# Graph layer: edge aggregation, linear residual, and softmax-weighted eight-expert feed-forward

A Trainium2 kernel in raw Bass, and a series of changes to it. Each change is traced through the code, then its result is given.

The kernel sorts 100000 edges by source block, then gathers normalised rows by indirect DMA and sums them with one-hot matmuls into `PN` or `PL`, which the vector engine adds into `accf`. The 49 blocks of 128 rows are handled in 14 groups: per group a linear layer is added to `xt`, followed by layer norm, a softmax router and eight experts of three matmul layers. Each fp32 hidden activation of an expert is split into an fp16 high part, written by the scalar engine, and an fp16 low part, formed by the vector engine as the ReLU result minus the high part; `PASSES` then runs three matmul passes. The tensor, scalar and vector engines each walk one loop over `x` (group `g`, expert `e`), with the next group's preparation and the remaining edge pairs threaded between the expert steps. All order between engines comes from counted semaphore waits.

## The inputs

The reference program's inputs, by name, type and shape:

~~~text
x: float32 [6250, 256]
src: int32 [100000]
dst: int32 [100000]
L0_gnn_W1: float32 [256, 512]
L0_gnn_b1: float32 [512]
L0_gnn_W2: float32 [512, 256]
L0_gnn_b2: float32 [256]
L0_ffn_Wr: float32 [256, 8]
L0_ffn_br: float32 [8]
L0_ffn_W1: float32 [8, 256, 256]
L0_ffn_b1: float32 [8, 256]
L0_ffn_g1: float32 [8, 256]
L0_ffn_be1: float32 [8, 256]
L0_ffn_m1: float32 [8, 256]
L0_ffn_v1: float32 [8, 256]
L0_ffn_W2: float32 [8, 256, 256]
L0_ffn_b2: float32 [8, 256]
L0_ffn_g2: float32 [8, 256]
L0_ffn_be2: float32 [8, 256]
L0_ffn_m2: float32 [8, 256]
L0_ffn_v2: float32 [8, 256]
L0_ffn_Wo: float32 [8, 256, 256]
L0_ffn_bo: float32 [8, 256]
~~~

## The kernel

This version passes the check below. Parts that the changes do not touch are left out, as marked.

~~~python
from contextlib import ExitStack
import concourse.bass as bass
from concourse import mybir
F32 = mybir.dt.float32
F16 = mybir.dt.float16
I32 = mybir.dt.int32
ALU = mybir.AluOpType
ACT = mybir.ActivationFunctionType
AX = mybir.AxisListType
ENG = mybir.EngineType
P = 128
N = 6250
D = 256
KD = D // P
HID = 512
KH = HID // P
E_EDGES = 100000
EX = 8
BINS = -(-N // P)
LAST = N - (BINS - 1) * P
NPAD = BINS * P
EP, EF = 125, 800
SW = 1024
NBLK = SW // P
TILES = -(-E_EDGES // P)
BOUND = TILES + BINS - 1
GT = 4
GS = [1, 2, 3, 3] + [GT] * 10
G = len(GS)
FIRST = [sum(GS[:g]) for g in range(G + 1)]
NENT = BOUND
NPAIR = NENT // 2
HE = NENT // 2
EPC = 10
CHUNKS = NENT // EPC
RW = 12
assert FIRST[G] == BINS and NENT % 2 == 0 and NENT == EPC * CHUNKS
SLOTS = 18
RING = SLOTS // 2
TK_SLOT = (SLOTS * D - NENT) // D
RE = (NENT - SLOTS) // 2
def need(bins):
    return BOUND * bins // BINS
def pairs_for(g):
    return -(-need(FIRST[g + 1]) // 2)
def entry_plan():
    done = PRO_PAIRS
    plan = []
    for g in range(G):
        for e in range(EX):
            goal, left = (pairs_for(g + 1), 4 - e) if e < 4 and g + 1 < G else \
                (pairs_for(g + 2), EX + 4 - e) if e >= 4 and g + 2 < G else (done, 1)
            n = -(-max(goal - done, 0) // left)
            places = [[] for _ in range(5)]
# ... lines 55 to 60 left out
    plan = [[[next(order) for _ in place] for place in step] for step in plan]
    assert done == NPAIR and len(flat) == NPAIR - PRO_PAIRS
    return plan
def halves_of(x):
    return 2 if GS[x // EX] > 2 else 1
def bank_users(plan):
    users = [("E", p) for p in range(PRO_PAIRS)]
    for x, places in enumerate(plan + [[[]] * 5]):
        for at in range(5):
            if at == 2 and x:
                users.append(("L", x - 1, 0))
            if at == 4 and x and halves_of(x - 1) == 2:
                users.append(("L", x - 1, 1))
            users += [("E", p) for p in places[at]]
    return users
BITS = 13
MASK = (1 << BITS) - 1
KEYBASE = 0x20000000
PADKEY = KEYBASE | (MASK << BITS) | MASK
EPS_LN = 1e-5
EPS_BN = 1e-3
WS = 64.0
BN_NAMES = ["b1", "g1", "be1", "m1", "v1", "b2", "g2", "be2", "m2", "v2"]
def build(nc, x, src, dst, gW1, gb1, gW2, gb2, Wr, br, bn, W1, W2, Wo, bo, out):
    xn_dram = nc.dram_tensor("xn_hilo", (NPAD, 2 * D), F16, kind="Internal").ap()
    xb_dram = nc.dram_tensor("x_plus_bias", (NPAD, D), F32, kind="Internal").ap()
    with ExitStack() as ctx:
        def sb(name, shape, dt):
            return ctx.enter_context(nc.sbuf_tensor(name, shape, dt))
        def ps(name, shape, dt=F32):
            return ctx.enter_context(nc.psum_tensor(name, shape, dt))
        def sem(name):
            return ctx.enter_context(nc.semaphore(name))
# ... lines 94 to 117 left out
        yT = sb("yT", [P, 2, 2, KD, GT * P], F16)
        zz = sb("zz", [P, 2, 2, GT * P], F32)
        h1 = sb("h1", [P, 2, 2, KD, GT * P], F16)
        h2 = sb("h2", [P, 2, 2, KD, GT * P], F16)
        stat = sb("stat", [P, GT, 6], F32)
        mv = sb("mv", [P, GT, 2], F32)
# ... lines 124 to 168 left out
        b1c = sb("b1c", [P, KH], F32)
        wst = h2[:].rearrange("p q a k n -> p (q a k n)").bitcast(F32).rearrange(
            "p (s k n) -> p s k n", s=4, k=KD)
        nst = onehot[:].rearrange("p e n -> p (e n)")[:, 0:4 * 2 * D].rearrange("p (s d) -> p s d", s=4)
        dsg = hs[:].rearrange("p a d -> p (a d)")[:, 0:7 * P].rearrange("p (j q) -> p j q", q=P)
        keyf = [zz[:, i].rearrange("p h n -> p (h n)") for i in range(2)]
        keyi = [k.bitcast(I32) for k in keyf]
        edges = h1[:].rearrange("p a b k n -> p (a b k n)").bitcast(I32)[:, 0:2 * EF].rearrange("p (s n) -> p s n", s=2)
        srcf = wsp[2][:].rearrange("p e k h d -> p (e k h d)").bitcast(F32)[:, 0:EF]
        cbi = nst[:, 0, 0:2 * (BINS + 1)].bitcast(I32)
# ... lines 179 to 187 left out
        srcs = yt32[:, 1024:1024 + NENT]
        h132 = h1[:].rearrange("p a b k n -> p (a b k n)").bitcast(F32)
        Pm = [h132[:, i * NENT:i * NENT + 2 * RE] for i in range(2)]
        PmA = junk[:].bitcast(F32)[:, 0:NBLK * SLOTS]
# ... lines 192 to 196 left out
        PA = ps("PA", [P, 2, 512])
        PB = ps("PB", [P, 2, 512])
        PT = ps("PT", [P, 2, 512])
        PN = ps("PN", [P, 2, D])
        PL = ps("PL", [P, 2, D])
        SHARED = (PN, PL)
        s = {n: sem(n) for n in (
# ... lines 204 to 210 left out
            "yT_done", "yhi_ready", "ylo_ready", "lg_done", "ex_ready", "w_ready", "wT_done", "wT_sb",
            "bo_done", "bo_added", "l1_done", "l2_done", "l3_done", "z1_ready", "z2_ready", "lo1_ready", "lo2_ready",
            "y3_added", "out0", "out1", "ord_ready", "mem0")}
        wst_in = [sem(f"wst_in{i}") for i in range(4)]
# ... lines 215 to 222 left out
        def loads_upto(g):
            return 16 * sum(GS[i] for i in range(g % 2, g + 1, 2))
        def bias_halves(g):
            return sum(halves_of(EX * i) for i in range(g))
        def all_thirds(x):
            return third[x, halves_of(x) - 1]
        def bank(user):
            return SHARED[place_of[user] % 2]
        turn_at = []
        block = ctx.enter_context(nc.Block())
        NW = 3 * EX + 1
        def piece(n):
            if n == 3 * EX:
                return Wr.rearrange("(k p) e -> p k e", p=P), EX, wrs[:, :, 0, :], wrs[:, :, 1, :]
            l, e = n // EX, n % EX
            w = (W1, W2, Wo)[l]
            return w[e].rearrange("(k p) n -> p k n", p=P), D, wsp[l][:, e, :, 0, :], wsp[l][:, e, :, 1, :]
# ... lines 240 to 258 left out
            def load_weights(pieces):
                for n in pieces:
                    w, width, _, _ = piece(n)
                    if n >= 4:
                        sp.wait_ge(s["whi_ready"], n - 3)
                        sp.wait_ge(s["wlo_ready"], n - 3)
                    sp.dma_start(wst[:, n % 4, :, 0:width], w).then_inc(wst_in[n % 4], 16)
# ... lines 266 to 281 left out
            def load_x(g):
                _, b = nc.values_load_multi_w_load_instructions(
                    ordi[0:1, FIRST[g]:FIRST[g + 1]], engines=[ENG.SP], min_val=0, max_val=BINS - 1,
                    skip_runtime_bounds_check_because=IN_RANGE)
                for i in range(GS[g]):
                    sp.dma_start(xt[:, g % 2, i, :], xb_dram[bass.ds(b[i] * P, P), :]).then_inc(s[f"xt_in{g % 2}"], 16)
            def store(g):
                _, b = nc.values_load_multi_w_load_instructions(
                    ordi[0:1, FIRST[g]:FIRST[g + 1]], engines=[ENG.SP], min_val=0, max_val=BINS - 1,
                    skip_runtime_bounds_check_because=IN_RANGE)
                sp.wait_ge(s["y3_added"], all_thirds(EX * g + EX - 1))
                for i in range(GS[g]):
                    sp.dma_start(out[bass.ds(b[i] * P, P), :], xt[:, g % 2, i, :]).then_inc(s[f"out{g % 2}"], 16)
# ... lines 295 to 304 left out
        def _(pool):
            c = [0]
            def step(ins):
                c[0] += 1
                ins.then_inc(s["consts"], 1)
# ... lines 310 to 331 left out
            split = [0]
            def bias(ins):
                split[0] += 1
                ins.then_inc(s["bo_split"], 1)
                pool.wait_ge(s["bo_split"], split[0])
            high, low = nst[0:3 * EX, 2, 0:D], xst[0:3 * EX, 0, :]
            pool.wait_ge(s["small_in"], 16 * 16)
            bias(pool.tensor_scalar(lowrow[:, 1:2], bcol[0:3 * EX, :], 2 * EX - 0.5, None, ALU.is_gt))
            bias(pool.tensor_scalar(lowrow[:, 0:1], lowrow[:, 1:2], -1.0, 1.0, ALU.mult, ALU.add))
            bias(pool.tensor_copy(high, bosb[:]))
            bias(pool.tensor_tensor(low, bosb[:], high, ALU.subtract))
            bias(pool.tensor_scalar(low, low, lowrow[:, 1:2], None, ALU.mult))
            bias(pool.tensor_scalar(bosb[:], high, lowrow[:, 0:1], None, ALU.mult))
            bias(pool.tensor_tensor(bo3[:], bosb[:], low, ALU.add))
            pool.wait_ge(s["x_summed"], BINS)
            pool.tensor_scalar(nmean[:], sums[:], -1.0 / D, None, ALU.mult).then_inc(s["nmean_ready"], 1)
            def weights_low(pieces):
                for n in pieces:
                    _, width, hi, lo = piece(n)
                    pool.wait_ge(s["whi_ready"], n + 1)
                    pool.tensor_tensor(lo, wst[:, n % 4, :, 0:width], hi, ALU.subtract).then_inc(s["wlo_ready"], 1)
# ... lines 353 to 372 left out
            for k in range(NENT):
                if k == TK_SLOT or k == SLOTS:
                    pool.wait_ge(s["ord_ready"], 1)
                if k >= SLOTS and k % 2 == 0:
                    pool.wait_ge(s["ent_done"], k // 2 - RING + 1)
                pool.indirect_dma_start(gbuf[:, k % SLOTS, :], None, xn_dram,
                                        bass.IndirectOffsetOnAxis(dsti[:, k:k + 1], 0)).then_inc(gat[k % SLOTS], 16)
        @block.scalar
        def _(act):
            act.wait_ge(s["srcf_ready"], 1)
            act.wait_ge(s["consts"], 18)
            for b in range(BINS + 1):
                if b:
                    act.wait_ge(s["counted"], b)
                nc.scalar.activation(junk[0:EP, :], srcf[0:EP, :], ACT.Sign, bias=cntb[0:EP, b:b + 1],
                                     accum_out=cnt[0:EP, b:b + 1]).then_inc(s["counted"], 1)
            act.wait_ge(s["small_in"], 16 * 16)
            for l in range(2):
                nc.scalar.activation(prw[:, l, 0, :], prm[:, 5 * l + 4, :], ACT.Sqrt,
                                     bias=epsbn[0:2 * EX, :]).then_inc(s["bn_sqrt"], 1)
            act.wait_ge(s["x_in"], 16 * 5)
            jk = junk[:, 0:D]
# ... lines 395 to 400 left out
            def weights_high(pieces):
                for n in pieces:
                    _, width, hi, _ = piece(n)
                    act.wait_ge(wst_in[n % 4], 16 * (n // 4 + 1))
                    part = wst[:, n % 4, :, 0:width]
                    nc.scalar.activation(hi, part, ACT.Copy, scale=WS)
                    nc.scalar.activation(part, part, ACT.Copy, scale=WS).then_inc(s["whi_ready"], 1)
            weights_high(range(W_FIRST))
            def prep(ins):
                ins.then_inc(s["prep_act"], 1)
# ... lines 411 to 423 left out
            for t in range(BINS):
                if t:
                    act.wait_ge(s["x_squared"], t)
                else:
                    act.wait_ge(s["x_summed"], BINS)
                nc.scalar.activation(jk, acc[:, t, :], ACT.Square, bias=nmean[:, t:t + 1],
                                     accum_out=sqs[:, t:t + 1]).then_inc(s["x_squared"], 1)
            act.wait_ge(s["x_squared"], BINS)
            nc.scalar.activation(xsd[:], sqs[:], ACT.Sqrt, bias=epsln[:], scale=1.0 / D).then_inc(s["xsd_ready"], 1)
            act.wait_ge(s["xnm_ready"], 1)
            for t in range(BINS):
                act.wait_ge(s["xb_ready"], t + 1)
                nc.scalar.activation(acc[:, t, :], acc[:, t, :], ACT.Identity, bias=xnm[:, t:t + 1],
                                     scale=xrs[:, t:t + 1]).then_inc(s["xn_ready"], 1)
                if t >= 4:
# ... lines 439 to 442 left out
            def rows(g):
                act.wait_ge(s["acc_done"], min(2 * pairs_for(g), NENT))
                _, b = nc.values_load_multi_w_load_instructions(
                    ordi[0:1, FIRST[g]:FIRST[g + 1]], engines=[ENG.Activation], min_val=0, max_val=BINS - 1,
                    skip_runtime_bounds_check_because=IN_RANGE)
                if g:
                    act.wait_ge(s["yT_done"], g)
                for i in range(GS[g]):
                    nc.scalar.activation(hs[:, i, :], accf[:, bass.ds(b[i] * D, D)], ACT.Copy).then_inc(s["hs_ready"], 1)
            def rows_T(g):
                w = GS[g] * P
                act.wait_ge(s["hT_done"], g + 1)
                if g:
                    act.wait_ge(s["lin_done"], g)
                for k in range(KD):
                    nc.scalar.activation(hT[:, k, 0:w], PT[:, k, 0:w], ACT.Copy).then_inc(s["hT_sb"], 1)
            def deviation(g):
                act.wait_ge(s["var_ready"], g + 1)
                nc.scalar.activation(sd[:, 0:GS[g]], mv[:, 0:GS[g], 1], ACT.Sqrt, bias=epsln[:]).then_inc(s["sd_ready"], 1)
            def normalise(g):
                act.wait_ge(s["nmr_ready"], g + 1)
                act.wait_ge(s["hT_done"], g + 1)
                for i in range(GS[g]):
                    nc.scalar.activation(hs[:, i, :], xt[:, g % 2, i, :], ACT.Identity, bias=nmr[:, i:i + 1],
                                         scale=rstd[:, i:i + 1]).then_inc(s["y_ready"], 1)
            def y_high(g):
                w = GS[g] * P
                act.wait_ge(s["yT_done"], g + 1)
                for k in range(KD):
                    nc.scalar.activation(yT[:, g % 2, 0, k, 0:w], PT[:, k, 0:w], ACT.Copy).then_inc(s["yhi_ready"], 1)
            def exps(g):
                act.wait_ge(s["max_ready"], g + 1)
                for i in range(GS[g]):
                    nc.scalar.activation(ew[:, i, :], lg[:, i, :], ACT.Exp, bias=nmx[:, i:i + 1],
                                         accum_out=es[:, i:i + 1]).then_inc(s["ex_ready"], 1)
            def weights_T(g):
                act.wait_ge(s["wT_done"], g + 1)
                nc.scalar.activation(wT[:, 0:GS[g] * P], PT[0:3 * EX, 0, 0:GS[g] * P], ACT.Copy).then_inc(s["wT_sb"], 1)
            def z1(x):
                e, w = x % EX, GS[x // EX] * P
                for h in range(2):
                    act.wait_ge(s["l1_done"], 2 * x + h + 1)
                    if x >= 2:
                        act.wait_ge(s["l2_done"], 2 * x - 2)
                    sc, sh = bns[:, 0, 2 * e + h:2 * e + h + 1], bnt[:, 0, 2 * e + h:2 * e + h + 1]
                    nc.scalar.activation(h1[:, e % 2, 0, h, 0:w], PA[:, h, 0:w], ACT.Relu, bias=sh, scale=sc)
                    nc.scalar.activation(PA[:, h, 0:w], PA[:, h, 0:w], ACT.Relu, bias=sh,
                                         scale=sc).then_inc(s["z1_ready"], 1)
            def z2(x):
                e, w = x % EX, GS[x // EX] * P
                for h in range(2):
                    act.wait_ge(s["l2_done"], 2 * x + h + 1)
                    if x >= 2:
                        act.wait_ge(s["l3_done"], all_thirds(x - 2))
                    sc, sh = bns[:, 1, 2 * e + h:2 * e + h + 1], bnt[:, 1, 2 * e + h:2 * e + h + 1]
                    nc.scalar.activation(h2[:, e % 2, 0, h, 0:w], PB[:, h, 0:w], ACT.Relu, bias=sh, scale=sc)
                    nc.scalar.activation(PB[:, h, 0:w], PB[:, h, 0:w], ACT.Relu, bias=sh,
                                         scale=sc).then_inc(s["z2_ready"], 1)
            act.wait_ge(s["ord_ready"], 1)
            act.wait_ge(s["xnlo_ready"], BINS)
            act.wait_ge(s["wlo_ready"], NW)
            rows(0)
            rows_T(0)
            deviation(0)
            normalise(0)
            y_high(0)
            exps(0)
            z1(0)
            for x in range(EX * G):
                g, e = divmod(x, EX)
                after = g + 1 < G
                if x + 1 < EX * G:
                    z1(x + 1)
                if after:
                    if e == 5:
                        deviation(g + 1)
                    if e == 4:
                        rows_T(g + 1)
                    if e == 6:
                        y_high(g + 1)
                if e == 1:
                    weights_T(g)
                z2(x)
                if after and e == 7:
                    exps(g + 1)
                if after and e == 3:
                    rows(g + 1)
                if after and e == 5:
                    normalise(g + 1)
        @block.vector
        def _(dve):
            V = nc.vector
# ... lines 535 to 550 left out
                def own(ins, wait=True):
                    np_[0] += 1
                    ins.then_inc(s["prep_own"], 1)
                    if wait:
                        dve.wait_ge(s["prep_own"], np_[0])
# ... lines 556 to 567 left out
            def compare(a_lo, a_hi, o_lo, o_hi):
                V.tensor_tensor(o_lo, a_lo, a_hi, ALU.min).then_inc(s["sorted_step"], 1)
                V.tensor_tensor(o_hi, a_hi, a_lo, ALU.max).then_inc(s["sorted_step"], 1)
                cnt_[0] += 2
                dve.wait_ge(s["sorted_step"], cnt_[0])
# ... lines 573 to 586 left out
                def st(ins, wait=True):
                    nS[0] += 1
                    ins.then_inc(s["sched_dve"], 1)
                    if wait:
                        dve.wait_ge(s["sched_dve"], nS[0])
# ... lines 592 to 665 left out
            for level in range(1, 11):
# ... lines 667 to 676 left out
                while d >= 2:
                    if level == 10 and d == 2:
                        last_step(keyf[cur[0]], keyf[1 - cur[0]], 2)
                    else:
# ... lines 681 to 684 left out
            for j in range(1, 8):
                for hf in range(2):
                    dve.wait_ge(s["turned"], 4 * (j - 1) + hf + 1)
                    part = slice(hf * 512, hf * 512 + 512)
                    a = PA[:, hf, :].rearrange("p (b m) -> p b m", m=1 << j)
                    o = keyf[1 - cur[0]][:, part].rearrange("p (b m) -> p b m", m=1 << j)
                    h = 1 << (j - 1)
# ... lines 692 to 711 left out
                dve.wait_ge(s["turned"], 4 * (j - 1) + 3)
                V.tensor_copy(khalf[:], PB[:, 0, :]).then_inc(s["sorted_step"], 1)
                cnt_[0] += 1
                dve.wait_ge(s["sorted_step"], cnt_[0])
                dve.wait_ge(s["turned"], 4 * (j - 1) + 4)
                compare(khalf[:], PB[:, 1, :], o[:, 0:512], o[:, 512:SW])
                cur[0] = 1 - cur[0]
                for d in range(9, 0, -1):
                    if d == 1 and j < 7:
                        last_step(keyf[cur[0]], keyf[1 - cur[0]], 2)
                    else:
# ... lines 723 to 730 left out
            def onehots(p):
                for k in (2 * p, 2 * p + 1):
                    ins = V.tensor_scalar(onehot[:, k % SLOTS, :], iota_row[:], srel[:, k:k + 1], None, ALU.is_equal)
                ins.then_inc(s["oh_ready"], 1)
# ... lines 735 to 767 left out
            def other_rows():
                V.tensor_scalar(srcs[:, SLOTS:].bitcast(I32), pati[:, SLOTS:], BITS, MASK, ALU.logical_shift_right,
                                ALU.bitwise_and).then_inc(s["select"], 1)
                dve.wait_ge(s["select"], NBLK + 4)
                V.tensor_copy(srcs[:, SLOTS:], srcs[:, SLOTS:].bitcast(I32)).then_inc(s["select"], 1)
                dve.wait_ge(s["select"], NBLK + 5)
                V.scalar_tensor_tensor(out=srel[:, SLOTS:], in0=bk[:, SLOTS:], scalar=-float(P), in1=srcs[:, SLOTS:],
                                       op0=ALU.mult, op1=ALU.add).then_inc(s["select"], 1)
                dve.wait_ge(s["select"], NBLK + 6)
            regs = [None]
            def load_bins(c):
                _, regs[0] = nc.values_load_multi_w_load_instructions(
                    bofs[0:1, c:c + 1, 0:EPC].rearrange("p c m -> p (c m)"), engines=[ENG.DVE],
                    min_val=0, max_val=(BINS - 1) * D,
                    skip_runtime_bounds_check_because=IN_RANGE)
            def add_pair(p, mask=True):
                if 2 * p % EPC == 0:
                    load_bins(2 * p // EPC)
                dve.wait_ge(s["ent_done"], p + 1)
                for i in range(2):
                    k = 2 * p + i
                    if i and mask and p + RING < NPAIR:
                        onehots(p + RING)
                    if k:
                        dve.wait_ge(s["acc_done"], k)
                    to = accf[:, bass.ds(regs[0][k % EPC], D)]
                    V.tensor_tensor(to, to, bank(("E", p))[:, i, :], ALU.add).then_inc(s["acc_done"], 1)
            count = [0]
            own_at = {}
            def own(ins, wait=True):
                ins.then_inc(s["own"], 1)
                count[0] = count[0] + 1
                if wait:
                    dve.wait_ge(s["own"], count[0])
            def linear_add(g):
                T, par = GS[g], g % 2
                dve.wait_ge(s[f"xt_in{par}"], loads_upto(g))
                dve.wait_ge(s["lin_done"], g + 1)
                for i in range(T):
                    own(V.tensor_tensor(xt[:, par, i, :], xt[:, par, i, :], PT[:, i // 2, (i % 2) * D:(i % 2) * D + D],
                                        ALU.add), i == T - 1)
            def statistics(g, part):
                T, par = GS[g], g % 2
                for i in range(*{0: (0, T // 2), 1: (T // 2, 3 * T // 4), 2: (3 * T // 4, T)}[part]):
                    own(V.bn_stats(stat[:, i, :], xt[:, par, i, :]), i == T - 1)
                if part < 2:
                    return
                own(V.memset(idle[:, 0:1], 0.0), False)
                for i in range(T):
                    ins = V.bn_aggr(mv[:, i, :], stat[:, i, :])
                    if i == T - 1:
                        ins.then_inc(s["var_ready"], 1)
            def shift(g):
                T = GS[g]
                dve.wait_ge(s["sd_ready"], g + 1)
                own(V.reciprocal(rstd[:, 0:T], sd[:, 0:T]))
                V.scalar_tensor_tensor(out=nmr[:, 0:T], in0=mv[:, 0:T, 0], scalar=-1.0, in1=rstd[:, 0:T],
                                       op0=ALU.mult, op1=ALU.mult).then_inc(s["nmr_ready"], 1)
            def y_low(g, k):
                w = GS[g] * P
                dve.wait_ge(s["yhi_ready"], g * KD + k + 1)
                V.tensor_tensor(yT[:, g % 2, 1, k, 0:w], PT[:, k, 0:w], yT[:, g % 2, 0, k, 0:w],
                                ALU.subtract).then_inc(s["ylo_ready"], 1)
            def maxima(g):
                T = GS[g]
                dve.wait_ge(s["lg_done"], g + 1)
                for i in range(T):
                    own(V.scalar_tensor_tensor(out=lg[:, i, :], in0=PT[:, 0, i * EX:(i + 1) * EX], scalar=1.0 / WS,
                                               in1=brb[:], op0=ALU.mult, op1=ALU.add), i == T - 1)
                own(V.tensor_reduce(mx[:, 0:T], lg[:, 0:T, :], AX.X, ALU.max))
                V.tensor_scalar(nmx[:, 0:T], mx[:, 0:T], -1.0, None, ALU.mult).then_inc(s["max_ready"], 1)
            def router(g):
                T = GS[g]
                dve.wait_ge(s["ex_ready"], FIRST[g + 1])
                own(V.reciprocal(er[:, 0:T], es[:, 0:T]))
                for i in range(T):
                    own(V.tensor_scalar(wn[:, i, :], ew[:, i, :], er[:, i:i + 1], None, ALU.mult), i == T - 1)
            def router_parts(g):
                T = GS[g]
                if g:
                    dve.wait_ge(s["wT_done"], g)
                own(V.tensor_copy(wh[:, 0:T, :], wn[:, 0:T, :]), False)
                own(V.tensor_scalar(w64[:, g % 2, 0:T, :], wn[:, 0:T, :], 1.0 / WS, None, ALU.mult))
                own_at[g] = count[0]
                V.tensor_tensor(w3[:, 0:T, EX:2 * EX], wn[:, 0:T, :], wh[:, 0:T, :], ALU.subtract).then_inc(s["w_ready"], 1)
                for i in (0, 2):
                    V.tensor_copy(w3[:, 0:T, i * EX:(i + 1) * EX], wh[:, 0:T, :]).then_inc(s["w_ready"], 1)
            def biases(g, half):
                T, par = GS[g], g % 2
                dve.wait_ge(s["bo_done"], g + 1)
                dve.wait_ge(s["y3_added"], third[EX * g, half])
                for i in range(2 * half, min(2 * half + 2, T)):
                    ins = V.tensor_tensor(xt[:, par, i, :], xt[:, par, i, :],
                                          PT[:, half, (i % 2) * D:(i % 2) * D + D], ALU.add)
                ins.then_inc(s["bo_added"], 1)
            def lo1(x, h):
                e, w = x % EX, GS[x // EX] * P
                dve.wait_ge(s["z1_ready"], 2 * x + h + 1)
                V.tensor_tensor(h1[:, e % 2, 1, h, 0:w], PA[:, h, 0:w], h1[:, e % 2, 0, h, 0:w],
                                ALU.subtract).then_inc(s["lo1_ready"], 1)
            def lo2(x, h):
                e, w = x % EX, GS[x // EX] * P
                dve.wait_ge(s["z2_ready"], 2 * x + h + 1)
                V.tensor_tensor(h2[:, e % 2, 1, h, 0:w], PB[:, h, 0:w], h2[:, e % 2, 0, h, 0:w],
                                ALU.subtract).then_inc(s["lo2_ready"], 1)
            def weigh(x, half):
                g, e = divmod(x, EX)
                T, par = GS[g], g % 2
                if half >= halves_of(x):
                    return
                dve.wait_ge(s["l3_done"], third[x, half])
                if e == 1:
                    dve.wait_ge(s["bo_added"], bias_halves(g) + half + 1)
                if e == 0:
                    dve.wait_ge(s["own"], own_at[g])
                else:
                    dve.wait_ge(s["y3_added"], third[x - 1, half])
                for i in range(2 * half, min(2 * half + 2, T)):
                    ins = V.scalar_tensor_tensor(out=xt[:, par, i, :], in0=bank(("L", x, half))[:, i % 2, :],
                                                 scalar=w64[:, par, i, e:e + 1],
                                                 in1=xt[:, par, i, :], op0=ALU.mult, op1=ALU.add)
                ins.then_inc(s["y3_added"], 1)
            for p in range(PRO_PAIRS):
                add_pair(p, p >= 4)
                if p == 3:
                    other_rows()
                    for q in range(4):
                        onehots(RING + q)
                if p == PRO_AT["linear"]:
                    linear_add(0)
                    for part in range(3):
                        statistics(0, part)
                if p == PRO_AT["shift"]:
                    shift(0)
                if p == PRO_AT["y_low"]:
# ... lines 903 to 907 left out
            for x in range(EX * G):
                g, e = divmod(x, EX)
                after = g + 1 < G
                for p in plan[x][0]:
                    add_pair(p)
                if x + 1 < EX * G:
                    lo1(x + 1, 0)
                if after and e == 5:
                    statistics(g + 1, 1)
                for p in plan[x][1]:
                    add_pair(p)
                if x + 1 < EX * G:
                    lo1(x + 1, 1)
                if e == 2:
                    biases(g, 0)
                if after and e == 5:
                    statistics(g + 1, 2)
                if after and e == 6:
                    y_low(g + 1, 0)
                if after and e == 7:
                    maxima(g + 1)
                if x:
                    weigh(x - 1, 0)
                for p in plan[x][2]:
                    add_pair(p)
                lo2(x, 0)
                if e == 2 and halves_of(x) == 2:
                    biases(g, 1)
                if after and e == 5:
                    shift(g + 1)
                if after and e == 6:
                    y_low(g + 1, 1)
                if after and e == 4:
                    linear_add(g + 1)
                for p in plan[x][3]:
                    add_pair(p)
                if e == 0:
                    router(g)
                if after and e == 4:
                    statistics(g + 1, 0)
                lo2(x, 1)
                if e == 0:
                    router_parts(g)
                if x:
                    weigh(x - 1, 1)
                for p in plan[x][4]:
                    add_pair(p)
            for half in range(2):
                weigh(EX * G - 1, half)
        @block.tensor
        def _(pe):
            T_ = nc.tensor
            pa, pb = [x_[:].rearrange("p a n -> p (a n)") for x_ in (PA, PB)]
            def prep():
                pe.wait_ge(s["gnnw_in"], 32)
                pe.wait_ge(s["consts"], 18)
                for k in range(KD):
                    for c in range(KH):
                        last = T_.transpose(PT[:, c // 2, (c % 2) * D + k * P:(c % 2) * D + k * P + P],
                                            gw1[:, k, c * P:(c + 1) * P], ident[:])
                last.then_inc(s["prep_pe"], 1)
                pe.wait_ge(s["prep_act"], KH + 1)
                for m in range(KD):
                    for c in range(KH):
                        T_.matmul(PN[:, m, :], w1T[:, c, m * P:(m + 1) * P], gw2[:, c, :], start=c == 0, stop=c == KH - 1)
                pe.wait_ge(s["small_in"], 16 * 16)
                for c in range(KH):
                    T_.matmul(PL[:, 0, :], b1b[:, c, :], gw2[:, c, :], start=c == 0, stop=False)
                T_.matmul(PL[:, 0, :], ones[0:1, :], b2r[:], start=False, stop=True)
                T_.matmul(PL[:, 1, 0:EX], ones[0:1, :], br1[:], start=True, stop=True).then_inc(s["prep_pe"], 1)
                pe.wait_ge(s["prep_dve"], 2)
                for l in range(2):
                    for q in range(2):
                        last = T_.transpose(PT[:, 0, (2 * l + q) * 16:(2 * l + q) * 16 + 16], prw[:, l, 2 + q, :],
                                            ident[0:2 * EX, 0:2 * EX])
                last.then_inc(s["prep_pe"], 1)
            upto = [0]
            def at(n):
                upto[0] = n
                return n
            def warm(bank):
                n = turn_at[sum(t <= upto[0] for t in turn_at)]
                if n - upto[0] < WARM_GAP:
                    return
                pe.wait_ge(s["sorted_step"], at(n - WARM_GAP + 2))
                for _ in range(WARM_N):
                    T_.matmul(bank[:, 0:P], ident[:], ones[:], start=True, stop=True)
# ... lines 995 to 1060 left out
            def entries(p):
                to = bank(("E", p))
                pe.wait_ge(s["oh_ready"], p + 1)
                evicted(("E", p))
                for i in range(2):
                    k = 2 * p + i
                    m = k % SLOTS
                    pe.wait_ge(gat[m], 16 * (k // SLOTS + 1))
                    T_.matmul(to[:, i, :], onehot[:, m, :], gbuf[:, m, 0:D], start=True, stop=False)
                    last = T_.matmul(to[:, i, :], onehot[:, m, :], gbuf[:, m, D:2 * D], start=False, stop=True)
                last.then_inc(s["ent_done"], 1)
            def rows_T(g):
                pe.wait_ge(s["hs_ready"], FIRST[g + 1])
                if g:
                    pe.wait_ge(s["bo_added"], bias_halves(g))
                for i in range(GS[g]):
                    for k in range(KD):
                        last = T_.transpose(PT[:, k, i * P:(i + 1) * P], hs[:, i, k * P:(k + 1) * P], ident[:])
                last.then_inc(s["hT_done"], 1)
            def linear(g):
                pe.wait_ge(s["hT_sb"], g * KD + KD)
                for i in range(GS[g]):
                    for k in range(KD):
                        last = T_.matmul(PT[:, i // 2, (i % 2) * D:(i % 2) * D + D], hT[:, k, i * P:(i + 1) * P],
                                         W12[:, k, :], start=k == 0, stop=k == KD - 1)
                last.then_inc(s["lin_done"], 1)
            def y_T(g):
                pe.wait_ge(s["y_ready"], FIRST[g + 1])
                for i in range(GS[g]):
                    for k in range(KD):
                        last = T_.transpose(PT[:, k, i * P:(i + 1) * P], hs[:, i, k * P:(k + 1) * P], ident[:])
                last.then_inc(s["yT_done"], 1)
            def logits(g):
                pe.wait_ge(s["yhi_ready"], g * KD + KD)
                pe.wait_ge(s["ylo_ready"], g * KD + KD)
                for i in range(GS[g]):
                    n = 0
                    for k in range(KD):
                        for wp, yp in PASSES:
                            last = T_.matmul(PT[:, 0, i * EX:(i + 1) * EX], yT[:, g % 2, yp, k, i * P:(i + 1) * P],
                                             wrs[:, k, wp, :], start=n == 0, stop=n == 5)
                            n += 1
                last.then_inc(s["lg_done"], 1)
            def weights_T(g):
                pe.wait_ge(s["w_ready"], g * 3 + 3)
                for i in range(GS[g]):
                    last = T_.transpose(PT[0:3 * EX, 0, i * P:(i + 1) * P], w3[:, i, :], ident[:])
                last.then_inc(s["wT_done"], 1)
            def biases(g):
                pe.wait_ge(s["wT_sb"], g + 1)
                for i in range(GS[g]):
                    last = T_.matmul(PT[:, i // 2, (i % 2) * D:(i % 2) * D + D], wT[:, i * P:(i + 1) * P], bo3[:],
                                     start=True, stop=True)
                last.then_inc(s["bo_done"], 1)
            def L1(x, h):
                g, e = divmod(x, EX)
                w = GS[g] * P
                if x >= 1:
                    pe.wait_ge(s["lo1_ready"], 2 * x + (h - 1))
                n = 0
                for k in range(KD):
                    for wp, yp in PASSES:
                        last = T_.matmul(PA[:, h, 0:w], wsp[0][:, e, k, wp, h * P:(h + 1) * P],
                                         yT[:, g % 2, yp, k, 0:w], start=n == 0, stop=n == 5)
                        n += 1
                last.then_inc(s["l1_done"], 1)
            def L2(x, h):
                g, e = divmod(x, EX)
                w = GS[g] * P
                if h == 0:
                    pe.wait_ge(s["z1_ready"], 2 * x + 2)
                    pe.wait_ge(s["lo1_ready"], 2 * x + 2)
                if x >= 1:
                    pe.wait_ge(s["lo2_ready"], 2 * x + (h - 1))
                n = 0
                for k in range(KD):
                    for wp, yp in PASSES:
                        last = T_.matmul(PB[:, h, 0:w], wsp[1][:, e, k, wp, h * P:(h + 1) * P],
                                         h1[:, e % 2, yp, k, 0:w], start=n == 0, stop=n == 5)
                        n += 1
                last.then_inc(s["l2_done"], 1)
            def L3(x, half):
                g, e = divmod(x, EX)
                if half >= halves_of(x):
                    return
                pe.wait_ge(s["z2_ready"], 2 * x + 2)
                pe.wait_ge(s["lo2_ready"], 2 * x + 2)
                evicted(("L", x, half))
                to = bank(("L", x, half))
                for i in range(2 * half, min(2 * half + 2, GS[g])):
                    n = 0
                    for k in range(KD):
                        for wp, yp in PASSES:
                            last = T_.matmul(to[:, i % 2, :], h2[:, e % 2, yp, k, i * P:(i + 1) * P],
                                             wsp[2][:, e, k, wp, :], start=n == 0, stop=n == 5)
                            n += 1
                last.then_inc(s["l3_done"], 1)
            for p in range(PRO_PAIRS):
                entries(p)
                if p == PRO_AT["rows_T"]:
                    rows_T(0)
                if p == PRO_AT["linear"]:
                    linear(0)
                if p == PRO_AT["y_T"]:
                    y_T(0)
            pe.wait_ge(s["wlo_ready"], NW)
            logits(0)
            L1(0, 0)
            L1(0, 1)
            for x in range(EX * G):
                g, e = divmod(x, EX)
                after = g + 1 < G
                if x + 1 < EX * G:
                    L1(x + 1, 0)
                for p in plan[x][0]:
                    entries(p)
                if after and e == 4:
                    rows_T(g + 1)
                if x + 1 < EX * G:
                    L1(x + 1, 1)
                for p in plan[x][1]:
                    entries(p)
                if e == 1:
                    weights_T(g)
                if after and e == 6:
                    y_T(g + 1)
                if e == 2:
                    biases(g)
                if x:
                    L3(x - 1, 0)
                L2(x, 0)
                for p in plan[x][2]:
                    entries(p)
                if after and e == 4:
                    linear(g + 1)
                L2(x, 1)
                for p in plan[x][3]:
                    entries(p)
                if x:
                    L3(x - 1, 1)
                for p in plan[x][4]:
                    entries(p)
                if after and e == 6:
                    logits(g + 1)
            for half in range(2):
                L3(EX * G - 1, half)
IN_RANGE = ("a bin is a sum of at most BINS - 1 ones of the schedule's masks, or the place of the one in a row "
            "of a permutation matrix, whatever the edges are")
PRO_PAIRS = 15
PRO_AT = {"rows_T": 9, "linear": 10, "shift": 11, "y_T": 12, "y_low": 13}
PLACES = {0: (), 1: (2,), 2: (0, 3), 3: (0, 2, 4), 4: (0, 1, 2, 4), 5: (0, 1, 2, 3, 4)}
SCHED_B = 11
SCHED_M = SCHED_B + 9
SCHED_T = SCHED_M + 5
W_FIRST = 12
WARM_GAP = 10
WARM_N = 10
LN_LAG = 3
PASSES = [(0, 0), (0, 1), (1, 0)]
LOCAL_CUR = 56 % 2
SORTED_IN = (56 + 28 + 70) % 2
def kernel(**inputs):
    import numpy as _np
    import concourse.bacc as _bacc
    from concourse import mybir as _mybir
    from concourse.bass_utils import run_bass_kernel_spmd as _run
    names = ["x", "src", "dst", "L0_gnn_W1", "L0_gnn_b1", "L0_gnn_W2", "L0_gnn_b2", "L0_ffn_Wr", "L0_ffn_br"]
    bn_names = ["L0_ffn_" + n for n in BN_NAMES]
    names += bn_names + ["L0_ffn_W1", "L0_ffn_W2", "L0_ffn_Wo", "L0_ffn_bo"]
    nc = _bacc.Bacc("TRN2", target_bir_lowering=False, num_devices=1)
    arrays, aps = {}, {}
    for name in names:
        a = _np.ascontiguousarray(inputs[name])
        arrays[f"in_{name}"] = a
        aps[name] = nc.dram_tensor(f"in_{name}", a.shape, _mybir.dt.from_np(a.dtype), kind="ExternalInput").ap()
    out = nc.dram_tensor("out_0", (NPAD, D), _mybir.dt.float32, kind="ExternalOutput").ap()
# ... lines 1237 to 1240 left out
~~~

## The check

Each version is built for the chip and then run in the instruction-level simulator with its race detector on. The run must end, and the outputs must be finite and agree with the reference within bounds. A version can fail by a data race (a PSUM bank conflict among them), a semaphore race, a deadlock, NaN or inf, wrong values, a read of memory that it has not written, or a refusal by the build. The simulator fills memory that was never written with NaN and refuses most reads of bytes that still belong to an earlier tile.

## Change 1, to the kernel above

~~~diff
--- before.py
+++ after.py
@@ -484,9 +484,11 @@
                     act.wait_ge(s["l1_done"], 2 * x + h + 1)
                     if x >= 2:
                         act.wait_ge(s["l2_done"], 2 * x - 2)
+                    if x >= 1:
+                        act.wait_ge(s["lo1_ready"], 2 * x + (h - 1))
                     sc, sh = bns[:, 0, 2 * e + h:2 * e + h + 1], bnt[:, 0, 2 * e + h:2 * e + h + 1]
                     nc.scalar.activation(h1[:, e % 2, 0, h, 0:w], PA[:, h, 0:w], ACT.Relu, bias=sh, scale=sc)
-                    nc.scalar.activation(PA[:, h, 0:w], PA[:, h, 0:w], ACT.Relu, bias=sh,
+                    nc.scalar.activation(zz[:, 0, h, 0:w], PA[:, h, 0:w], ACT.Relu, bias=sh,
                                          scale=sc).then_inc(s["z1_ready"], 1)
             def z2(x):
                 e, w = x % EX, GS[x // EX] * P
@@ -494,9 +496,11 @@
                     act.wait_ge(s["l2_done"], 2 * x + h + 1)
                     if x >= 2:
                         act.wait_ge(s["l3_done"], all_thirds(x - 2))
+                    if x >= 1:
+                        act.wait_ge(s["lo2_ready"], 2 * x + (h - 1))
                     sc, sh = bns[:, 1, 2 * e + h:2 * e + h + 1], bnt[:, 1, 2 * e + h:2 * e + h + 1]
                     nc.scalar.activation(h2[:, e % 2, 0, h, 0:w], PB[:, h, 0:w], ACT.Relu, bias=sh, scale=sc)
-                    nc.scalar.activation(PB[:, h, 0:w], PB[:, h, 0:w], ACT.Relu, bias=sh,
+                    nc.scalar.activation(zz[:, 1, h, 0:w], PB[:, h, 0:w], ACT.Relu, bias=sh,
                                          scale=sc).then_inc(s["z2_ready"], 1)
             act.wait_ge(s["ord_ready"], 1)
             act.wait_ge(s["xnlo_ready"], BINS)
@@ -863,12 +867,12 @@
             def lo1(x, h):
                 e, w = x % EX, GS[x // EX] * P
                 dve.wait_ge(s["z1_ready"], 2 * x + h + 1)
-                V.tensor_tensor(h1[:, e % 2, 1, h, 0:w], PA[:, h, 0:w], h1[:, e % 2, 0, h, 0:w],
+                V.tensor_tensor(h1[:, e % 2, 1, h, 0:w], zz[:, 0, h, 0:w], h1[:, e % 2, 0, h, 0:w],
                                 ALU.subtract).then_inc(s["lo1_ready"], 1)
             def lo2(x, h):
                 e, w = x % EX, GS[x // EX] * P
                 dve.wait_ge(s["z2_ready"], 2 * x + h + 1)
-                V.tensor_tensor(h2[:, e % 2, 1, h, 0:w], PB[:, h, 0:w], h2[:, e % 2, 0, h, 0:w],
+                V.tensor_tensor(h2[:, e % 2, 1, h, 0:w], zz[:, 1, h, 0:w], h2[:, e % 2, 0, h, 0:w],
                                 ALU.subtract).then_inc(s["lo2_ready"], 1)
             def weigh(x, half):
                 g, e = divmod(x, EX)
@@ -937,21 +941,21 @@
                     shift(g + 1)
                 if after and e == 6:
                     y_low(g + 1, 1)
-                if after and e == 4:
-                    linear_add(g + 1)
                 for p in plan[x][3]:
                     add_pair(p)
                 if e == 0:
                     router(g)
+                lo2(x, 1)
                 if after and e == 4:
-                    statistics(g + 1, 0)
-                lo2(x, 1)
+                    linear_add(g + 1)
                 if e == 0:
                     router_parts(g)
                 if x:
                     weigh(x - 1, 1)
                 for p in plan[x][4]:
                     add_pair(p)
+                if after and e == 4:
+                    statistics(g + 1, 0)
             for half in range(2):
                 weigh(EX * G - 1, half)
         @block.tensor
@@ -1131,7 +1135,7 @@
                     pe.wait_ge(s["z1_ready"], 2 * x + 2)
                     pe.wait_ge(s["lo1_ready"], 2 * x + 2)
                 if x >= 1:
-                    pe.wait_ge(s["lo2_ready"], 2 * x + (h - 1))
+                    pe.wait_ge(s["z2_ready"], 2 * x + (h - 1))
                 n = 0
                 for k in range(KD):
                     for wp, yp in PASSES:
@@ -1174,12 +1178,12 @@
                     L1(x + 1, 0)
                 for p in plan[x][0]:
                     entries(p)
-                if after and e == 4:
-                    rows_T(g + 1)
                 if x + 1 < EX * G:
                     L1(x + 1, 1)
                 for p in plan[x][1]:
                     entries(p)
+                if after and e == 4:
+                    rows_T(g + 1)
                 if e == 1:
                     weights_T(g)
                 if after and e == 6:
@@ -1191,11 +1195,11 @@
                 L2(x, 0)
                 for p in plan[x][2]:
                     entries(p)
-                if after and e == 4:
-                    linear(g + 1)
                 L2(x, 1)
                 for p in plan[x][3]:
                     entries(p)
+                if after and e == 4:
+                    linear(g + 1)
                 if x:
                     L3(x - 1, 1)
                 for p in plan[x][4]:
~~~

The ReLU copies that `z1` and `z2` left in `PA` and `PB` go to `zz`, with matching reads and waits, and the `rows_T`, `linear`, `linear_add` and first `statistics` calls move later. Two things are to be checked: whether each half of `zz` is read by `lo1` or `lo2` before its next overwrite, and whether the three engines meet the moved calls without a circular wait.

In `z1(x)` the new wait asks `lo1_ready` for `2 * x + (h - 1)`. `lo1(x - 1, h)` makes increment 2(x − 1) + h + 1, the same number, so `zz[:, 0, h]` is read before its next write. `lo2_ready` guards `zz[:, 1, h]` by the same arithmetic, and both increments fall in the vector engine's preceding iteration. The sort keys (`keyf`) also lie in `zz`, but `z1(0)` needs `l1_done`, which comes after `logits(0)` and so after `y_low` of group 0, which the vector engine issues after its sort steps. In the expert loop `PB[:, h]` is now read by `z2` alone, and `L2(x, h)` waits for the `z2_ready` increment of `z2(x - 1)` on that half.

At `e == 4` the tensor engine issues both `L1(x + 1, h)`, `rows_T`, both `L2(x, h)`, then `linear`. The scalar engine consumes in that order: `z1(x + 1)`, `rows_T`, `z2(x)`; it gives `hT_sb`, which `linear` needs, before `z2(x)`. The vector engine passes `lo2(x, 1)` without needing `lin_done`, and only then waits for it in `linear_add`. `linear` stands ahead of `L3(x - 1, 1)`, so it needs nothing that follows `linear_add`. The moved `statistics` comes after the additions and before part 1 at `e == 5`. Each wait is met by earlier work.

Verdict: it passes the check.

Result: the version passed the check.

## Change 2, on top of change 1

~~~diff
--- before.py
+++ after.py
@@ -1120,7 +1120,7 @@
                 g, e = divmod(x, EX)
                 w = GS[g] * P
                 if x >= 1:
-                    pe.wait_ge(s["lo1_ready"], 2 * x + (h - 1))
+                    pe.wait_ge(s["z1_ready"], 2 * x + (h - 1))
                 n = 0
                 for k in range(KD):
                     for wp, yp in PASSES:
~~~

From the second expert on, `L1` waits on `z1_ready` in place of `lo1_ready`, with the same count. Two things are to be checked: whether the count `2 * x + (h - 1)` of `z1_ready` covers every remaining read of `PA[:, h]` before `L1` overwrites it, and whether both parts of `h1` are still ordered between `lo1`, `L2` and the next writer.

`z1(x - 1)` issues two activations per half that read `PA[:, h]`, one into `h1` and one into `zz[:, 0, h]`. Only the second carries `z1_ready`, as increment 2(x − 1) + h + 1 = 2x + h − 1, exactly the count in `L1(x, h)`. The Trainium skill's page "PSUM — Partial Sum Buffer" states that ScalarE's queue is strict FIFO, so this increment stands for both reads. In the version it starts from, `lo1` takes its operand from `zz`, so in the expert loop `PA[:, h]` has no other reader and the count is enough.

`h1[:, e % 2]` gets part 0 from `z1(x)` and part 1 from `lo1(x, h)`. `L2(x, 0)` waits for `z1_ready` and `lo1_ready` at `2 * x + 2`, so all four pieces are written and the subtraction has read part 0. The next writer of that index is `z1(x + 2)`, which waits for `l2_done` at 2(x + 2) − 2 = 2x + 2, the second `L2(x, h)`. `lo1(x + 2, h)` follows through `z1_ready`. `L1` writes neither `h1` nor `zz`, so its earlier start disturbs nothing.

Verdict: it passes the check.

Result: the version passed the check.

## Change 3, to the kernel above

~~~diff
--- before.py
+++ after.py
@@ -1116,7 +1116,7 @@
                 g, e = divmod(x, EX)
                 w = GS[g] * P
                 if x >= 1:
-                    pe.wait_ge(s["lo1_ready"], 2 * x + (h - 1))
+                    pe.wait_ge(s["z1_ready"], 2 * x + (h - 1))
                 n = 0
                 for k in range(KD):
                     for wp, yp in PASSES:
~~~

From the second expert on, `L1` waits on `z1_ready` in place of `lo1_ready`, with the same count, and nothing else changes. Two things are to be checked: whether `lo1` of the previous expert has finished with `PA[:, h]` before `L1` writes it, and whether the count `2 * x + (h - 1)` of `z1_ready` covers both activations of `z1` on that half.

`lo1(x - 1, h)` still reads `PA[:, h, 0:w]` on the vector engine, and its own wait is `z1_ready` at 2(x − 1) + h + 1 = 2x + h − 1. `L1(x, h)` now waits for exactly the same count before its matmuls write `PA[:, h, 0:w]`. At x = 1, h = 0, both `lo1(0, 0)` and `L1(1, 0)` are released by `z1_ready` reaching 1. `L1(1, 0)` is the next tensor-engine work after `L1(0, 1)`, with no other wait between. Nothing orders the vector read of `PA[:, 0]` before the tensor write to that bank.

The count does cover the scalar engine: only the second activation of `z1` increments `z1_ready`, and it follows the first in a strict FIFO. Those reads are finished, but the subtraction on another engine is not.

The Trainium skill's page "PSUM — Partial Sum Buffer" states that two engines on one bank and quadrant at once raise a collision and that the hardware does not arbitrate. The matmul and the subtraction race on `PA`.

Verdict: it fails with a data race.

Result: the version failed with a data race.

~~~text
PsumBankConflict: PSUM bank conflict (core 0): PE WRITE(PA) and the earlier DVE READ(PA) both use PSUM bank 0, partitions 0-31, and nothing orders them: the earlier instruction is DVE instruction #547 and engine PE is only synchronized with DVE instructions through #546. Two engines may not access one 2048-byte PSUM bank within the same 32-partition quadrant at the same time, reads included and whether or not their bytes overlap (here partitions 0-127 on DVE and 0-127 on PE): the bank is one single-ported RAM per partition and the hardware does not arbitrate. On trn2 the NEFF runs to completion and NRT reports TRAINIUM_NC_ERROR_TYPE_PSUM_COLLISION (NRT_EXEC_COMPLETED_WITH_ERR, code 1004), a colliding read can return corrupted data and a colliding Activation or DVE write is mostly dropped; measured for every pairing of a PE write, an Activation read or write and a DVE read or write in one block, clean across quadrants and across banks. Order the two with a semaphore wait, or put them on different banks. (neuron-cc's scheduler fences such pairs, in a pass concourse does not run; Tile serializes the accesses to each PSUM bank.)
[cut]
~~~
